# A change to a kernel

A Trainium2 kernel in raw Bass. Each change is traced through the code before it is run; then its result is given, and at the end why.

## The inputs

From the reference program:

~~~python
kernel_name = 'mk_vit_tower_d1_tok_img768_r4_e944db'
~~~

The reference program's inputs, by name, type and shape:

~~~text
x: float32 [64, 4, 96, 96]
L0_tok_ln1_g: float32 [4096]
L0_tok_ln1_b: float32 [4096]
L0_tok_W_proj: float32 [4096, 192]
L0_tok_b_proj: float32 [192]
L0_tok_ln2_g: float32 [192]
L0_tok_ln2_b: float32 [192]
L0_attn_theta: float32 [96]
L0_attn_W_combine: float32 [192, 96]
L0_ffn_router_w: float32 [8, 192]
L0_ffn_Wg: float32 [8, 768, 192]
L0_ffn_Wu: float32 [8, 768, 192]
L0_ffn_Wd: float32 [8, 192, 768]
~~~

## The kernel

This version passes the check below. Parts that the changes do not touch are left out, as marked.

~~~python
import math
from contextlib import ExitStack
import concourse.bass as bass
from concourse import mybir
def vit_tower(nc, x, ln1_g, ln1_b, w_proj, b_proj, ln2_g, ln2_b, theta, w_comb, router,
              w_exp, out, slot_x):
    f32 = mybir.dt.float32
    f16 = mybir.dt.float16
    bf16 = mybir.dt.bfloat16
    i32 = mybir.dt.int32
    u32 = mybir.dt.uint32
    ALU = mybir.AluOpType
    ACT = mybir.ActivationFunctionType
    AX = mybir.AxisListType.X
    TILES, P, KT, TOKX = x.shape
    TOK = TOKX - 1
    ONE_Q = TOK // 32 * 32
    D = w_proj.shape[1]
# ... lines 19 to 22 left out
    SPARE = 128
    NTOK = out.shape[0] - SPARE
    LAST = NTOK - (TILES - 1) * TOK
# ... lines 26 to 33 left out
    E, _, EW = w_exp.shape
# ... lines 35 to 39 left out
    CHUNK = P
    MORE = (2 * NTOK - 1) // CHUNK
    CHUNKS = E + MORE
    ROW = D + (P - D2) + 2
    NP = 8
    PW = EW // NP
    STAGES = 7
    NW = 8
    GROUPS = [(0, 2), (2, 4), (4, 5)]
    EPS = 1e-5
    BIG = 512.0
    MAGIC = 1.5 * 2.0 ** 23
    FULL_TURN = 6.283185
    TWO_PI_A = 6.28125
    TWO_PI_B = 2 * math.pi - TWO_PI_A
    RSQRT_SEED = float(0x5F1FFFF9)
    RSQRT_FIRST = 0.703952253
    RSQRT_BACK = (2.38924456, 3.0 / RSQRT_FIRST ** 2)
    RSQRT_GAIN = 0.5 * (1 + 3.2e-7) * RSQRT_FIRST ** 3
# ... lines 59 to 73 stand in the diff
        return splits_of(n, on_pool(n))
    def spread(ap, dim, n):
        shape = list(ap.shape)
        shape[dim] = n
        return ap.broadcast_to(shape)
    ctx = ExitStack()
    with ctx:
        def sb(name, shape, dt=f32):
            return ctx.enter_context(nc.sbuf_tensor(name, shape, dt))
        def sem(name):
            return ctx.enter_context(nc.semaphore(name))
        experts = sb("experts", [P, E * EW])
        flat = experts[:, :]
        hi_w = flat.bitcast(f16)
        lo_w = flat.bitcast(bf16)
        at = EARLY * EW
        gw = flat[:, at:at + KT * (D + 1)].rearrange("p (k d) -> p k d", k=KT)
        at += KT * (D + 1)
        xbuf = flat[:, at:at + 2 * KT * TOKX].rearrange("p (b k t) -> p b k t", b=2, k=KT)
        at += 2 * KT * TOKX
        GS = 4
        NG = KT // GS
        sq = flat[:, at:at + 2 * GS * TOK].rearrange("p (b k t) -> p b k t", b=2, k=GS)
        at += 2 * GS * TOK
        ssq2 = flat[:, at:at + 2 * GS * TOK].rearrange("p (b k t) -> p b k t", b=2, k=GS)
        at += 2 * GS * TOK
        def carve(size, dt=f32):
            nonlocal at
            at += size
            assert at <= E * EW
            return flat[:, at - size:at].bitcast(dt)
        diff = carve(P, i32)
        part = carve(TOK, i32)
# ... lines 107 to 113 stand in the diff
        home_i = carve(E, i32)
        away_i = carve(E, i32)
        wraw = flat[:, 2 * EW:2 * EW + KT * D].rearrange("p (k d) -> p k d", k=KT)
        stage = sb("stage", [P, STAGES, PW])
        gcol = sb("gcol", [P, KT])
        bcol = sb("bcol", [P, KT])
        ones = sb("ones", [P, P])
        share = sb("share", [P, 1])
        junk = sb("junk", [P, 8])
        ones_b = sb("ones_b", [P, P], bf16)
        ident = sb("ident", [P, P])
        ident_h = sb("ident_h", [P, P], f16)
        before = sb("before", [P, P], bf16)
        mask = sb("mask", [P, 2, TOK], f16)
        c_iota = sb("c_iota", [P, MORE, E])
        home = sb("home", [P, E])
        away = sb("away", [P, E])
        pow8 = sb("pow8", [P, MORE])
# ... lines 132 to 135 left out
        validi = sb("validi", [P, TILES], i32)
# ... lines 137 to 177 left out
        xs = sb("xs", [P, TILES, 2, ROW])
        top = sb("top", [P, TILES, 8])
        logit = sb("logit", [P, TILES, E])
        topi = sb("topi", [P, TILES, 8], u32)
# ... lines 182 to 192 left out
        base = sb("base", [P, E])
        posm = sb("posm", [P, 2, TILES, E])
        posf = sb("posf", [P, 2, TILES])
        posi = sb("posi", [P, 2, TILES], u32)
        cmp = sb("cmp", [P, MORE, E])
        cexp = sb("cexp", [P, MORE])
        word = sb("word", [P, 1])
        wordi = sb("wordi", [P, 1], i32)
        wboth = sb("wboth", [P, 3, TILES, E])
        meta = sb("meta", [P, TILES, E, 3], f16)
        slot_row = sb("slot_row", [P, E], u32)
# ... lines 204 to 210 left out
        xc = reuse_shared(4 * ROW).rearrange("p (j w) -> p j w", j=4)
        x1h = reuse_shared(2 * CHUNK, f16).rearrange("p (j k t) -> p j k t", j=2, k=2)
        x1l = reuse_shared(CHUNK, f16).rearrange("p (j t) -> p j t", j=2)
# ... lines 214 to 218 left out
        slot1 = sb("slot1", [P, CHUNK])
# ... lines 220 to 223 left out
        picks3 = late[:, TILES * PARTS:TILES * (PARTS + 3 * CHUNK)].rearrange("p (b t c) -> p b t c", b=3, t=TILES)
        picks1 = h0[:, :, :].rearrange("p t d -> p (t d)").bitcast(f16)[:, 0:TILES * CHUNK].rearrange("p (t c) -> p t c", t=TILES)
# ... lines 226 to 229 left out
        def pcol(b, off, n, rows=P):
            return ps[0:rows, b * BANK + off:b * BANK + off + n]
# ... lines 232 to 234 left out
            return 3 * BANK if t == 1 else t * 256
        def ssq_at(t):
            return (7 * BANK + 400 if t < 2 else t // 2 * BANK + 500) + t
        def in_group(g, off, n, rows):
            return ps[0:rows, g * BANK + off:g * BANK + off + n]
        LOGITS = BANK - 2 * E
        def embedded(t, off, width):
            return ps[0:TOK, emb_at(t) + off:emb_at(t) + off + width]
        SCRATCH = 468
        def scratch(g, n, off=0):
            return ps[0:TOK, g * BANK + SCRATCH + off:g * BANK + SCRATCH + off + n]
        w_in = [sem(f"w_in{j}") for j in range(NW)]
        first_in = [[sem(f"x{t}_in{j}") for j in range(NW)] for t in range(2)]
        x_in = [[sem(f"x_in{b}{q}") for q in range(XQ)] for b in range(2)]
        gain_in = sem("gain_in")
# ... lines 250 to 256 stand in the diff
        blank_out = sem("blank_out")
        pool_consts = sem("pool_consts")
        vec_consts = sem("vec_consts")
        gw_ready = sem("gw_ready")
        gw_scaled = sem("gw_scaled")
        csum_step = sem("csum_step")
        csum_ready = sem("csum_ready")
        c1_ready = sem("c1_ready")
        c_bcast = sem("c_bcast")
        sq_ready = sem("sq_ready")
        sq_used_pool = sem("sq_used_pool")
        sq_used_vec = sem("sq_used_vec")
        ssq_ready_pool = sem("ssq_ready_pool")
        ssq_done = sem("ssq_done")
        tok_step = sem("tok_step")
# ... lines 272 to 287 left out
        xs_ready = sem("xs_ready")
# ... lines 289 to 303 left out
        scattered = sem("scattered")
# ... lines 305 to 322 left out
        NSTEP = CHUNKS * STEPS
# ... lines 324 to 328 left out
        def wait_added(eng, t, j):
            if j >= 1:
                eng.wait_ge(sq_used_vec if vec_ssq(t) else sq_used_pool, (NG - 1) * (t // 2) + j)
        def squared(t, j):
            return 2 * j + t + 1 if t < 2 else NG * t + j + 1
        def term(t, j):
            return sq[:, t if t < 2 else j % 2]
        def wait_x(eng, t, j):
            if t < 2:
                eng.wait_ge(first_in[t][j], 16)
            else:
                eng.wait_ge(x_in[t % 2][j * XQ // NW], 16 * (t // 2))
        def wait_tok(eng, t, q=XQ - 1):
            eng.wait_ge(tok_step, 2 * q + t + 1 if t < 2 else XQ * t + q + 1)
        def wait_split(eng, n):
            for pool in (True, False):
# ... lines 345 to 360 stand in the diff
        @block.sync
        def _(sp):
            def load_x(t, q):
                ks = slice(q * KT // XQ, (q + 1) * KT // XQ)
                wait_tok(sp, t - 2, q)
                sp.wait_ge(sq_ready, squared(t - 2, (q + 1) * NG // XQ - 1))
                if t < 4:
                    sp.wait_ge(sq_ready, squared(1, (q + 1) * NG // XQ - 1))
                sp.dma_start(xbuf[:, t % 2, ks, :], x[t, :, ks, :]).then_inc(x_in[t % 2][q], 16)
            def load_w(j):
                ks = slice(j * KC, (j + 1) * KC)
                sp.dma_start(wraw[:, ks, :], wsrc[:, ks, :]).then_inc(w_in[j], 16)
            def load_pieces(n0, n1):
                for n in range(n0, n1):
                    e, j = divmod(n, NP)
                    k = n % STAGES
                    if n >= STAGES:
                        sp.wait_ge(split_pool if on_pool(n - STAGES) else split_vec, splits(n - STAGES))
                    sp.dma_start(stage[:, k, :], w_exp[e, :, j * PW:(j + 1) * PW]).then_inc(stage_in[k], 16)
            sp.dma_start(gcol[:, :], ln1_g).then_inc(gain_in, 16)
            sp.dma_start(bcol[:, :], ln1_b).then_inc(bias_in, 16)
            wsrc = w_proj.rearrange("(p k) d -> p k d", p=P)
            for j in range(NW):
                ks = slice(j * KC, (j + 1) * KC)
                load_w(j)
                for t in range(2):
                    sp.dma_start(xbuf[:, t, ks, :], x[t, :, ks, :]).then_inc(first_in[t][j], 16)
            for dst, src in ((theta_b, theta), (bproj_b, b_proj), (ln2g_b, ln2_g), (ln2b_b, ln2_b)):
                sp.dma_start(dst[:, :], spread(src.rearrange("(o n) -> o n", o=1), 0, P)).then_inc(consts_in, 16)
            sp.dma_start(wcomb[:, :], w_comb).then_inc(consts_in, 16)
            sp.dma_start(rt1[:, :], router[0:P, :]).then_inc(consts_in, 16)
            sp.dma_start(rt2[:, :], router[P:D, :]).then_inc(consts_in, 16)
            load_pieces(0, 2)
            load_x(2, 0)
            load_x(3, 0)
            load_pieces(2, 3)
            load_x(2, 1)
            load_x(3, 1)
            load_pieces(3, 4)
            load_x(2, 2)
            load_x(3, 2)
            load_pieces(4, 7)
            load_x(2, 3)
            load_x(3, 3)
            load_pieces(7, 9)
            load_x(4, 0)
            load_pieces(9, 11)
            load_x(4, 1)
            load_x(4, 2)
            load_pieces(11, 13)
# ... lines 411 to 418 stand in the diff
            sp.dma_start(slots[:, :, ROW - 2:ROW - 1].bitcast(i32), spare_row[:, :].rearrange("p (c o) -> p c o", o=1),
                         allow_slow_non_contiguous=True).then_inc(blank_out, 16)
            load_pieces(22, 44)
            sp.wait_ge(xn_ready, len(GROUPS))
# ... lines 423 to 440 stand in the diff
        def _(pool):
            steps = [0]
            def link(ins):
                steps[0] += 1
                ins.then_inc(pchain, 1)
                pool.wait_ge(pchain, steps[0])
            g = nc.gpsimd
            g.memset(ones[:, :], 1.0)
            g.memset(halfpi[:, :], math.pi / 2)
            g.memset(share[:, :], scaled_by(1.0) / KD)
            g.memset(blank[:, :], 0.0)
            g.memset(qv[:, :, :], 0.0)
            link(g.memset(den_sum[:, :, :], 0.0))
            for a in range(HA):
                g.memset(den_sum[:, a, a * DK:(a + 1) * DK], 1.0)
            g.memset(den_sum[:, 0, HA * DK:GROUP], 1.0)
            g.memset(cum[:, :, :], 0.0)
            for c in range(MORE):
                g.memset(pow8[:, c:c + 1], 8.0 ** c)
            link(g.iota(diff[:, :], pattern=[[-1, P]], base=0, channel_multiplier=1))
            for b in range(HB):
                r = slice(32 * b, 32 * b + 32)
                link(g.iota(part[r, :], pattern=[[0, TOK]], base=0, channel_multiplier=1))
                link(g.iota(imgd[r, :, :], pattern=[[1, IMGS], [0, SEQ]], base=0, channel_multiplier=-1))
            g.iota(e1_i[:, :], pattern=[[1, E]], base=1, channel_multiplier=0)
            g.iota(c_iota_i[:, :, :], pattern=[[1, MORE], [0, E]], base=0, channel_multiplier=0)
# ... lines 467 to 473 stand in the diff
                for j in range(j0, j1):
                    pool.wait_ge(sq_ready, squared(t, j))
                    g.tensor_tensor(acc, acc, term(t, j), ALU.add).then_inc(sq_used_pool, 1)
                    wait_added(pool, t, j)
                if j1 == NG:
                    g.tensor_tensor(acc[:, 0:2], acc[:, 0:2], acc[:, 2:4], ALU.add).then_inc(ssq_ready_pool, 1)
            def rests(n0, n1):
                for n in range(n0, n1):
                    if on_pool(n):
                        take_rest(pool, g, n)
            def low_parts(gr):
                t0, t1 = GROUPS[gr]
                pool.wait_ge(parts_high, gr + 1)
# ... lines 487 to 494 stand in the diff
            rests(1, 2)
            square_adds(0, 7, NG)
            rests(2, 3)
            square_adds(2, 1, 4)
            rests(3, 4)
            square_adds(2, 4, 5)
            rests(4, 5)
            square_adds(2, 5, NG)
            rests(5, 12)
            square_adds(4, 1, 3)
            rests(12, 14)
            g.tensor_copy(c_iota[:, :, :], c_iota_i[:, :, :])
# ... lines 507 to 536 stand in the diff
                    rows = TOK if t < TILES - 1 else LAST
                    pool.indirect_dma_start(
                        out=slot_x, out_offset=bass.IndirectOffsetOnAxis(ap=posi[0:rows, k, t:t + 1], axis=0),
# ... lines 540 to 550 stand in the diff
                    out=out, out_offset=bass.IndirectOffsetOnAxis(ap=rows, axis=0),
                    in_=yc[:, c % YB, :], in_offset=None, compute_op=ALU.add).then_inc(y_out[c % YB], 16)
            def expert_word():
                pool.wait_ge(ends_ready, 1)
                link(g.tensor_tensor(cmp[:, :, :], c_iota[:, :, :], spread(cum[:, 1:2, HALF:], 1, MORE), ALU.subtract))
                link(g.tensor_scalar(cmp[:, :, :], cmp[:, :, :], 0.0, None, ALU.is_ge))
                link(g.tensor_tensor(cmp[:, :, 0:4], cmp[:, :, 0:4], cmp[:, :, 4:8], ALU.add))
                link(g.tensor_tensor(cmp[:, :, 0:2], cmp[:, :, 0:2], cmp[:, :, 2:4], ALU.add))
                link(g.tensor_tensor(cexp[:, :], cmp[:, :, 0], cmp[:, :, 1], ALU.add))
                link(g.tensor_scalar(cexp[:, :], cexp[:, :], float(E - 1), None, ALU.min))
                link(g.tensor_tensor(cexp[:, :], cexp[:, :], pow8[:, :], ALU.mult))
                link(g.tensor_tensor(cexp[:, 0:4], cexp[:, 0:4], cexp[:, 4:8], ALU.add))
                link(g.tensor_tensor(cexp[:, 0:2], cexp[:, 0:2], cexp[:, 2:4], ALU.add))
                link(g.tensor_tensor(word[:, :], cexp[:, 0:1], cexp[:, 1:2], ALU.add))
                g.tensor_copy(wordi[:, :], word[:, :]).then_inc(word_ready, 1)
# ... lines 566 to 588 stand in the diff
            a = nc.scalar
            def squares(t, j0, j1):
                for j in range(j0, j1):
                    wait_x(sc, t, j)
                    if j == 0:
                        if t == 2:
                            sc.wait_ge(csum_ready, 1)
                        elif t > 2:
                            sc.wait_ge(ssq_done, 5 - t)
                    elif t < 2:
                        wait_added(sc, t, j - 1)
                    elif j > 2:
                        wait_added(sc, t, j - 2)
                    else:
                        wait_added(sc, j % 2 if t == 2 else t - 1, NG - 1 if t == 2 or j == 1 else NG - 2)
# ... lines 604 to 614 stand in the diff
                t0, t1 = GROUPS[gr]
                n = t1 - t0
                sc.wait_ge(angle_ready, gr + 2)
                a.activation(in_group(gr, n * Q, n * Q, TOK), in_group(gr, 0, n * Q, TOK), ACT.Sin,
                             bias=halfpi[0:TOK, 0:1], scale=-FULL_TURN).then_inc(cos_ready, 1)
            def repeat(gr, l):
                t0, t1 = GROUPS[gr]
                n = t1 - t0
                sc.wait_ge(halves_ready, 2 * gr + l + 1)
                if gr == 2 and l == 0:
                    sc.wait_ge(qT_done, 1)
                half = qhl[0:TOK, 0:n, :, l, :].rearrange("p t h d -> p (t h) d").rearrange("p h (o d) -> p h o d", o=1)
                one, two = (qab[0:TOK, side, t0 % SLOTS:t0 % SLOTS + n].rearrange("p t h r d -> p (t h) r d") for side in range(2))
                a.copy(one.rearrange("p h (o l) d -> p h o l d", o=2)[:, :, :, l, :], spread(half, 2, 2))
                last = a.copy(two[:, :, 2 * l:2 * l + 2, :], spread(half, 2, 2))
                if l:
                    last.then_inc(qab_ready, n)
            def turned(t):
                sc.wait_ge(qT_done, t + 1)
                if t:
                    sc.wait_ge(scores_done, t)
                a.copy(qabT[:, :, 0:TOK], ps_qT[:, 0:2 * HA * TP].rearrange("p (g t) -> p g t", t=TP)[:, :, 0:TOK]).then_inc(qT_ready, 1)
            def attend(t):
                sc.wait_ge(scores_done, t + 1)
                if t >= 2:
                    sc.wait_ge(pv_done, t - 1)
                elif t == 1:
                    sc.wait_ge(c_bcast, 1)
# ... lines 643 to 645 left out
            def rows(g):
                t0, t1 = GROUPS[g]
                n = t1 - t0
                sc.wait_ge(xnT_done, g + 1)
                if g:
                    sc.wait_ge(logits_done, g)
                a.copy(xnT[:, 0, 0:n, :], in_group(g, 0, n * TOK, P).rearrange("p (t c) -> p t c", t=n))
                a.copy(xnT[0:D2, 1, 0:n, :], in_group(g, 2 * TOK, n * TOK, D2).rearrange("p (t c) -> p t c", t=n)).then_inc(xnT_ready, 1)
            def parts_of(g):
                t0, t1 = GROUPS[g]
                sc.wait_ge(xn_ready, g + 1)
                a.copy(parts[0:TOK, t0:t1, 0:D], xs[0:TOK, t0:t1, 0, 0:D]).then_inc(parts_high, 1)
            def both_choices(g):
                t0, t1 = GROUPS[g]
                for k in range(2):
                    if k:
                        a.copy(xs[0:TOK, t0:t1, k, 0:D], xs[0:TOK, t0:t1, 0, 0:D])
                    last = a.copy(xs[0:TOK, t0:t1, k, D:ROW - 2], xs[0:TOK, t0:t1, 0, P:D])
                last.then_inc(xs_ready, 1)
            def table(n, func):
                a.activation(junk[:, n:n + 1], (halfpi if n else gcol)[:, 0:1], func)
            def scaled(j, h0, h1):
                sc.wait_ge(w_in[j], 16)
# ... lines 669 to 675 left out
            sc.wait_ge(gain_in, 16)
# ... lines 677 to 686 left out
            high_parts(0, 1)
            first_squares(5, 1, 6, 0)
            high_parts(1, 2)
            first_squares(6, 0, NG, 0)
            wait_tok(sc, 0)
            a.copy(c1_row, ps[ONE_Q:TOKX, emb_at(0):emb_at(0) + D]).then_inc(c1_ready, 1)
            high_parts(2, 3)
            squares(2, 0, 3)
            high_parts(3, 4)
            squares(2, 3, 5)
            high_parts(4, 6)
            squares(2, 5, 6)
            sc.wait_ge(pool_consts, 1)
            turn = ps[0:TOK, 4 * BANK:4 * BANK + Q]
            sc.wait_ge(angle_ready, 1)
            a.activation(turn, turn, ACT.Abs).then_inc(abs_done, 1)
            sc.wait_ge(abs_done, 1)
            a.activation(ctheta[0:TOK, :], turn, ACT.Sin, bias=halfpi[0:TOK, 0:1], scale=-1.0).then_inc(cos_ready, 1)
            high_parts(6, 7)
            squares(2, 6, NG)
            high_parts(7, 10)
            squares(3, 0, 1)
            high_parts(10, 11)
# ... lines 710 to 712 left out
            high_parts(11, 12)
# ... lines 714 to 719 left out
            high_parts(12, 14)
            table(1, ACT.Exp)
            squares(4, 2, 4)
            turned(0)
            high_parts(14, 15)
            squares(4, 4, 5)
            attend(0)
            squares(4, 5, 6)
            turned(1)
            high_parts(15, 16)
            table(2, ACT.Sin)
            squares(4, 6, 7)
            high_parts(16, 18)
            squares(4, 7, NG)
            cosine_of(1)
            table(3, ACT.Exp)
# ... lines 736 to 763 stand in the diff
            def silu(n):
                sc.wait_ge(gu_done, n + 1)
                if n >= 2:
                    sc.wait_ge(hid_ready, n - 1)
                a.activation(act[:, n % 2, :], pcol(n % 3, 0, BLK), ACT.Silu).then_inc(act_ready, 1)
            def hidden_high(n):
                if n < OWN:
                    sc.wait_ge(hid_ready, n + 1)
                    if n >= 2:
                        sc.wait_ge(down_step, n - 1)
                else:
                    sc.wait_ge(hidT_done, n - OWN + 1)
                a.copy(hh[:, n % 2], hid_at(n).rearrange("p (h t) -> p h t", h=HT)).then_inc(hh_ready, 1)
# ... lines 777 to 797 stand in the diff
                if n >= 1:
                    hidden_high(n - 1)
                if r == 1 and c + 1 < CHUNKS:
# ... lines 801 to 808 stand in the diff
        def _(dve):
            v = nc.vector
            steps = [0]
            def link(ins):
                steps[0] += 1
                ins.then_inc(vchain, 1)
                dve.wait_ge(vchain, steps[0])
            def rests(n0, n1):
                for n in range(n0, n1):
                    if not on_pool(n):
                        take_rest(dve, v, n)
            def begin(ins):
                steps[0] += 1
                ins.then_inc(vchain, 1)
# ... lines 823 to 831 left out
            def seed(t0, n, vv):
                return v.tensor_scalar(rs_seed[0:TOK, t0:t0 + n].bitcast(i32), vv.bitcast(i32), -0.5, RSQRT_SEED, ALU.mult, ALU.add)
# ... lines 834 to 862 left out
            def gains(j, h0=0):
                dve.wait_ge(w_in[j], 16)
                for h in range(h0, 2):
                    ks = slice(j * KC + 2 * h, j * KC + 2 * h + 2)
                    v.tensor_tensor(gw[:, ks, 0:D], wraw[:, ks, :], spread(gcol[:, ks].rearrange("p (k o) -> p k o", o=1), 2, D),
# ... lines 868 to 898 left out
            dve.wait_ge(pool_consts, 1)
# ... lines 900 to 912 left out
            v.tensor_scalar(spare_id[:, :], validi[:, 0:1], float(NTOK), None, ALU.add)
            v.tensor_scalar(row_no[:, :], validi[:, :], -float(NTOK), None, ALU.add)
            v.tensor_copy(e1[:, :], e1_i[:, :])
            link(v.tensor_scalar(valid[:, :], validi[:, :], float(NTOK), None, ALU.is_lt))
            v.tensor_scalar(slot1[:, :], diff[:, :], -1.0, own1[:, :], ALU.mult, ALU.add)
            v.tensor_scalar(pick_one, part[ONE_Q:TOKX, :], float(TOK - ONE_Q), None, ALU.is_equal)
            v.tensor_tensor(e_valid[:, :, :], spread(e1[:, :].rearrange("p (o e) -> p o e", o=1), 1, TILES),
                            spread(valid[:, :].rearrange("p (t o) -> p t o", o=1), 2, E), ALU.mult).then_inc(vec_consts, 1)
            dve.wait_ge(vec_consts, 1)
# ... lines 922 to 936 left out
            v.tensor_tensor(csum, csum, pcol(6, 0, D), ALU.add).then_inc(csum_ready, 1)
# ... lines 938 to 956 left out
            def first_norm(g):
# ... lines 958 to 960 left out
                dve.wait_ge(ssq_done, t1)
# ... lines 962 to 997 left out
            def queries(g):
# ... lines 999 to 1002 left out
                link(v.tensor_tensor(q, cosq, spread(ctheta[0:TOK, :].rearrange("p (o d) -> p o d", o=1), 1, n), ALU.mult))
                high, low = (qhl[0:TOK, 0:n, :, l, :].rearrange("p t h d -> p (t h) d") for l in range(2))
# ... lines 1005 to 1007 left out
                v.tensor_copy(high, qs).then_inc(halves_ready, 1)
                dve.wait_ge(halves_ready, 2 * g + 1)
                v.tensor_tensor(low, qs, high, ALU.subtract).then_inc(halves_ready, 1)
# ... lines 1011 to 1027 left out
            def choose(g):
# ... lines 1029 to 1042 left out
                v.tensor_tensor(first, e_valid[0:TOK, ts], spread(choice[:, :, 0:1], 2, E), ALU.is_equal)
                link(v.tensor_tensor(hot[0:TOK, 1, ts], e_valid[0:TOK, ts], spread(choice[:, :, 1:2], 2, E), ALU.is_equal))
# ... lines 1045 to 1057 left out
            values(1)
            first_norm(2)
            inverse_sums(0)
            weighed(0)
            second_norm(2)
            angles(2)
            inverse_sums(1)
            weighed(1)
            queries(2)
            values(2)
            normed(0, 2)
            inverse_sums(2)
            weighed(2)
            normed(2, 3)
            choose(0)
# ... lines 1073 to 1078 stand in the diff
                v.tensor_tensor(picks(c)[0:TOK], spread(slot1[0:TOK, :].rearrange("p (o c) -> p o c", o=1), 1, TILES),
                                spread(val_c, 2, CHUNK), ALU.is_equal).then_inc(picks_ready, 1)
            dve.wait_ge(ranks_done, 1)
            te = TILES * E
            ranks = pcol(6, 0, te).rearrange("p (t e) -> p t e", e=E)
            chosen = ps[0:TOK, 6 * BANK + te + E:6 * BANK + 2 * te + E].rearrange("p (t e) -> p t e", e=E)
            dve.wait_ge(either_ready, len(GROUPS))
            link(v.scalar_tensor_tensor(chosen, ranks[0:TOK], 1.0, either[0:TOK, 0:TILES, :], ALU.add, ALU.mult))
            pick(0, chosen[:, :, 0:1])
            v.tensor_copy(slot_val[0:TOK], chosen)
            pick(1, chosen[:, :, 1:2])
            dve.wait_ge(picks_ready, 2)
            dve.wait_ge(gexp_ready, 1)
            room = 6 * BANK + 128
            def beside(n, rows=TOK):
# ... lines 1094 to 1096 left out
                return ps[0:rows, room - n:room]
            def by_expert(w):
                return w.rearrange("p (t e) -> p t e", e=E)
            def over(w):
                return spread(w.rearrange("p (o e) -> p o e", o=1), 1, TILES)
            def along(w):
                return spread(w.rearrange("p (t o) -> p t o", o=1), 2, E)
# ... lines 1104 to 1109 left out
            v.tensor_scalar(far, near, float(CHUNK), None, ALU.is_ge)
# ... lines 1111 to 1113 left out
            link(v.tensor_scalar(fulls, counts, 1.0 / CHUNK, -1.0 / CHUNK - 0.5 + 0.5 / CHUNK, ALU.mult, ALU.add))
# ... lines 1115 to 1117 left out
            v.tensor_scalar(base[:, :], fulls, MAGIC, 0.0, ALU.subtract, ALU.max)
# ... lines 1119 to 1122 left out
            v.tensor_copy(xs[0:TOK, :, 0, ROW - 1:ROW].rearrange("p t o -> p (t o)"), share)
            v.tensor_copy(xs[0:TOK, :, 1, ROW - 1:ROW].rearrange("p t o -> p (t o)"), second)
# ... lines 1125 to 1133 left out
            link(v.tensor_tensor(fulls, ends, base[:, :], ALU.subtract))
            v.tensor_scalar(meta[0:TOK, :, :, 2], wboth[0:TOK, 0], 4096.0, None, ALU.mult).then_inc(meta_ready, 1)
            link(v.scalar_tensor_tensor(base[:, :], fulls, float(CHUNK), away[:, :], ALU.mult, ALU.add))
            link(v.tensor_tensor(far, far, over(base[0:TOK, :]), ALU.mult))
# ... lines 1138 to 1150 left out
                dst = hid_at(n) if n < OWN else hid[:, n % 2, :]
                v.tensor_tensor(dst, act[:, n % 2, :], pcol(n % 3, BLK, BLK), ALU.mult).then_inc(hid_ready, 1)
            def hidden_low(n):
                dve.wait_ge(hh_ready, n + 1)
                v.tensor_tensor(hl[:, n % 2], hid_at(n).rearrange("p (h t) -> p h t", h=HT), hh[:, n % 2],
                                ALU.subtract).then_inc(hidT_ready, 1)
            def rows_low(c):
                dve.wait_ge(xh_ready, c + 1)
                v.tensor_tensor(x1l[:, c % 2, :], pcol(7, 0, CHUNK), x1h[:, c % 2, 0, :], ALU.subtract)
                v.tensor_tensor(x1h[D2:P, c % 2, 1, :], ps[D2:P, 7 * BANK + CHUNK:7 * BANK + 2 * CHUNK], x1h[D2:P, c % 2, 1, :],
                                ALU.subtract).then_inc(xcT_ready, 1)
            def slot_facts(c):
                dve.wait_ge(xcT_done, c + 3)
                dve.wait_ge(xcT_ready, c + 3)
                facts = pcol(7, 3 * CHUNK, 3)
# ... lines 1166 to 1188 stand in the diff
            mm = nc.tensor.matmul
            tr = nc.tensor.transpose
            def embed(t, k0, k1):
                m = TOKX if t == 0 else TOK
                dst = ps[0:m, emb_at(t):emb_at(t) + D + 1]
                for k in range(k0, k1):
                    j = k // KC
                    if k % KC == 0 and (t < 2 or j % 2 == 0):
                        wait_x(pe, t, j)
                    if t == 0 and k % 2 == 0:
                        h = k % KC // 2
                        if j % 2 == 0:
                            pe.wait_ge(gw_ready, j + h + 1)
                        elif j < NW - 1 or h == 0:
                            pe.wait_ge(gw_scaled, j + h)
# ... lines 1204 to 1208 left out
            def square_sum(t):
# ... lines 1210 to 1215 left out
                last.then_inc(ssq_done, 1)
            def keep_busy(bank, n):
                for _ in range(n):
                    mm(pcol(bank, 0, BANK), ones_b[:, :], spread(ones_b[:, :].rearrange("p (o c) -> p o c", o=1), 1, BANK // P), start=True, stop=True)
# ... lines 1220 to 1229 left out
            def scores(t):
# ... lines 1231 to 1233 left out
                for b in range(HB):
                    r = slice(32 * b, 32 * b + 32)
                    dst = ps[0:TOK, (3 + b) * BANK:(3 + b) * BANK + HA * TOK]
                    mm(dst, mask[r, 0, :], spread(mask[r, 1:2, :], 1, HA), start=True, stop=False)
# ... lines 1238 to 1280 left out
            pe.wait_ge(pool_consts, 1)
            square_sum(0)
            pe.wait_ge(c1_ready, 1)
            pe.wait_ge(csum_ready, 1)
            pe.wait_ge(vec_consts, 1)
# ... lines 1286 to 1327 left out
            keep_busy(4, 1)
            route(2)
            keep_busy(4, 7)
            pe.wait_ge(either_ready, len(GROUPS))
            mm(pcol(6, 0, (TILES + 1) * E), before[:, :], either[:, :, :].rearrange("p t e -> p (t e)"), start=True, stop=False)
            for t in range(TILES):
                last = mm(pcol(6, (t + 1) * E, (TILES - t) * E), ones_b[:, :], spread(either[:, t:t + 1, :], 1, TILES - t),
                          start=False, stop=t == TILES - 1)
            last.then_inc(ranks_done, 1)
            keep_busy(5, 3)
            def seat(c):
                for t in range(TILES):
                    rows = TOK if t < TILES - 1 else LAST
                    mm(pcol(7, 3 * CHUNK, 3), picks(c)[0:rows, t, :], meta[0:rows, t, c, :], start=t == 0, stop=t == TILES - 1)
# ... lines 1342 to 1353 stand in the diff
                        for t in range(TILES):
                            rows = TOK if t < TILES - 1 else LAST
                            last = mm(pcol(7, part_n * CHUNK, CHUNK), parts[0:rows, t, part_n * P:(part_n + 1) * P], picks(c)[0:rows, t, :],
                                      start=t == 0, stop=t == TILES - 1)
# ... lines 1358 to 1364 stand in the diff
            keep_busy(5, 1)
            word_reg = pe.alloc_register("chunk_word")
            offs = [pe.alloc_register(f"expert_off{k}") for k in range(2)]
            TOP = 8 ** MORE - 1
            def offset(c):
                return c * 2 * EW if c < E else pe.snap(offs[c % 2], min_val=0, max_val=(E - 1) * 2 * EW)
            def part_w(which, off, col, n):
                w = hi_w if which == 0 else lo_w
                if isinstance(off, int):
                    at = off + which * EW + col
                    return w[:, at:at + n]
                return w[:, bass.ds(off + (which * EW + col), n)]
            def gate_up(n, off):
                c, r = divmod(n, STEPS)
# ... lines 1379 to 1381 left out
                if c < E:
                    for j in range(2 * HT):
                        dst = pcol(n % 3, j * P, CHUNK)
# ... lines 1385 to 1419 left out
            for n in range(NSTEP):
                c, r = divmod(n, STEPS)
                if r == 0:
                    if c < E:
                        wait_split(pe, NP * (c + 1) - 1)
# ... lines 1425 to 1427 left out
                    if c >= E:
                        w0 = pe.snap(word_reg, min_val=0, max_val=TOP)
                        pe.reg_mov(offs[c % 2], ((w0 >> (3 * (c - E))) & 7) * (2 * EW))
# ... lines 1431 to 1434 left out
                if r == 1 and c + 1 < CHUNKS:
# ... lines 1436 to 1438 left out
            down(NSTEP - 2, offset(CHUNKS - 1))
            turn_hidden(NSTEP - 1)
            down(NSTEP - 1, offset(CHUNKS - 1))
def kernel(x, L0_tok_ln1_g, L0_tok_ln1_b, L0_tok_W_proj, L0_tok_b_proj, L0_tok_ln2_g, L0_tok_ln2_b,
# ... lines 1443 to 1446 left out
    P, PATCH, SEQ, IMGS, TILES, BLK = 128, 32, 9, 13, 5, 256
# ... lines 1448 to 1458 left out
    E, HID, D = Wg.shape
# ... lines 1460 to 1462 left out
    w_exp = np.concatenate([gu[:, :P], np.concatenate([gu[:, P:], gu[:, P:]], axis=1), wd], axis=2)
# ... lines 1464 to 1466 left out
    ins = {
# ... lines 1468 to 1472 left out
        "router": np.asarray(L0_ffn_router_w).T, "w_exp": w_exp,
# ... lines 1474 to 1480 left out
    args.append(nc.dram_tensor("slot_x", (chunks * P, 2 * P + 2), mybir.dt.float32, kind="Internal").ap())
# ... lines 1482 to 1484 left out
~~~

## The check

Each version is built for the chip and then run in the instruction-level simulator with its race detector on. The run must end, and the outputs must be finite and agree with the reference within bounds. A version can fail by a data race, a semaphore race, a deadlock, NaN or inf, wrong values, a read of memory that it has not written, or a refusal by the build. The simulator fills memory that was never written with NaN and refuses most reads of bytes that still belong to an earlier tile.

## Change 1, to the kernel above

~~~diff
--- before.py
+++ after.py
@@ -59,15 +59,13 @@
     EARLY = 4
     YB = 4
     PB = 4
-    POOL_PIECES = 42
-    LATE_PIECES = (50,53,56,59,62,63)
-    STORED = 5
-    ACT_EXPERTS = 3
+    VEC_PIECES = (30, 41, 43, 46, 48, 50, 52, 53, 55, 57, 58, 60, 61, 62)
     XQ = 4
     def scaled_by(times):
         return 1.0 / (RSQRT_GAIN * times) ** 2
     def on_pool(n):
-        return n < POOL_PIECES or n in LATE_PIECES
+        return n not in VEC_PIECES
+    VEC_AT = VEC_PIECES[1:]
     def splits_of(n, pool):
         return sum(on_pool(i) == pool for i in range(n + 1))
     def splits(n):
@@ -107,7 +105,7 @@
         imgd = carve(TOK, i32).rearrange("p (i r) -> p i r", i=IMGS)
         mask_f = carve(3 * TOK).rearrange("p (a t) -> p a t", a=3)
         blank = carve(ROW)
-        spare_row = carve(CHUNKS - STORED, i32)
+        spare_row = carve(MORE, i32)
         theta_b = carve(Q)
         e1_i = carve(E, i32)
         c_iota_i = carve(MORE * E, i32).rearrange("p (c e) -> p c e", e=E)
@@ -250,7 +248,6 @@
         bias_in = sem("bias_in")
         consts_in = sem("consts_in")
         stage_in = [sem(f"stage_in{j}") for j in range(STAGES)]
-        high_in = [sem(f"high_in{j}") for j in range(ACT_EXPERTS, E)]
         hi_done = sem("hi_done")
         split_vec = sem("split_vec")
         split_pool = sem("split_pool")
@@ -345,16 +342,12 @@
                 if count := splits_of(n, pool):
                     eng.wait_ge(split_pool if pool else split_vec, count)
         def wait_rows(eng, c):
-            d = c - STORED
+            d = c - E
             eng.wait_ge(xc_in[d % 4], 16 * (d // 4 + 1))
         def take_rest(eng, ops, n):
             e, j = divmod(n, NP)
             to = 2 * e * EW + j * PW
-            if e < ACT_EXPERTS:
-                eng.wait_ge(hi_done, n + 1)
-            else:
-                eng.wait_ge(high_in[e - ACT_EXPERTS], 16)
-                eng.wait_ge(stage_in[n % STAGES], 16 * (n // STAGES + 1))
+            eng.wait_ge(hi_done, n + 1)
             ops.tensor_tensor(lo_w[:, to + EW:to + EW + PW], stage[:, n % STAGES, :], hi_w[:, to:to + PW],
                               ALU.subtract).then_inc(split_pool if on_pool(n) else split_vec, 1)
         block = ctx.enter_context(nc.Block())
@@ -411,8 +404,8 @@
             load_x(4, 3)
             load_pieces(13, 15)
             sp.wait_ge(pool_consts, 1)
-            slots = slot_x.rearrange("(c p) w -> p c w", p=CHUNK)[:, STORED:CHUNKS, :]
-            sp.dma_start(slots[:, :, 0:ROW], spread(blank[:, :].rearrange("p (o w) -> p o w", o=1), 1, CHUNKS - STORED)).then_inc(blank_out, 16)
+            slots = slot_x.rearrange("(c p) w -> p c w", p=CHUNK)[:, E:CHUNKS, :]
+            sp.dma_start(slots[:, :, 0:ROW], spread(blank[:, :].rearrange("p (o w) -> p o w", o=1), 1, MORE)).then_inc(blank_out, 16)
             sp.dma_start(out[NTOK:NTOK + SPARE, :], blank[0:SPARE, 0:D]).then_inc(blank_out, 16)
             load_pieces(15, 22)
             sp.wait_ge(blank_out, 32)
@@ -423,18 +416,13 @@
             for a, n, rows in ((0, TILES - 1, TOK), (TILES - 1, 1, LAST)):
                 sp.dma_start(out[a * TOK:a * TOK + n * rows, :].rearrange("(t p) d -> p t d", p=rows),
                              h1[0:rows, a:a + n, :]).then_inc(out_base, 16)
-            load_pieces(44, 57)
-            def load_rows(c):
-                d = c - STORED
+            load_pieces(44, NP * E)
+            sp.wait_ge(scattered, 16 * 2 * TILES)
+            for c in range(E, CHUNKS):
+                d = c - E
                 if d >= 4:
                     sp.wait_ge(y_out[(c - 4) % YB], 16 * ((c - 4) // YB + 1))
                 sp.dma_start(xc[:, d % 4, :], slot_x[c * CHUNK:(c + 1) * CHUNK, :]).then_inc(xc_in[d % 4], 16)
-            sp.wait_ge(scattered, 16 * 2 * TILES)
-            for c in range(STORED, STORED + 4):
-                load_rows(c)
-            load_pieces(57, NP * E)
-            for c in range(STORED + 4, CHUNKS):
-                load_rows(c)
             for j in range(YB):
                 sp.wait_ge(y_out[j], 16 * (CHUNKS // YB))
         @block.gpsimd
@@ -467,7 +455,7 @@
             g.iota(home_i[:, :], pattern=[[CHUNK, E]], base=0, channel_multiplier=0)
             g.iota(away_i[:, :], pattern=[[-CHUNK, E]], base=(E - 1) * CHUNK, channel_multiplier=0)
             g.iota(validi[:, :], pattern=[[TOK, TILES]], base=0, channel_multiplier=1)
-            g.iota(spare_row[:, :], pattern=[[0, CHUNKS - STORED]], base=NTOK, channel_multiplier=1).then_inc(pool_consts, 1)
+            g.iota(spare_row[:, :], pattern=[[0, MORE]], base=NTOK, channel_multiplier=1).then_inc(pool_consts, 1)
             pool.wait_ge(pool_consts, 1)
             def square_adds(t, j0, j1):
                 acc = ssq(t)
@@ -487,8 +475,6 @@
                 g.tensor_tensor(parts[0:TOK, t0:t1, D:P + P], xs[0:TOK, t0:t1, 0, P:D], parts[0:TOK, t0:t1, P:D], ALU.subtract)
                 g.tensor_tensor(parts[0:TOK, t0:t1, P + P:], xs[0:TOK, t0:t1, 0, 0:P], parts[0:TOK, t0:t1, 0:P],
                                 ALU.subtract).then_inc(parts_ready, 1)
-            def high_by_dma(e):
-                pool.dma_start(hi_w[:, 2 * e * EW:2 * e * EW + EW], w_exp[e, :, :]).then_inc(high_in[e - ACT_EXPERTS], 16)
             square_adds(0, 1, 6)
             rests(0, 1)
             square_adds(0, 6, 7)
@@ -507,30 +493,20 @@
             g.tensor_copy(home[:, :], home_i[:, :])
             link(g.tensor_copy(away[:, :], away_i[:, :]))
             square_adds(4, 3, 4)
-            pool.wait_ge(csum_ready, 1)
-            for e in range(ACT_EXPERTS, EARLY):
-                high_by_dma(e)
             rests(14, 15)
             square_adds(4, 4, 6)
             rests(15, 16)
             square_adds(4, 6, NG)
-            rests(16, 17)
-            wait_tok(pool, TILES - 1)
-            pool.wait_ge(ssq_done, TILES)
-            pool.wait_ge(blank_out, 48)
-            pool.wait_ge(vec_consts, 1)
-            for e in range(EARLY, E):
-                high_by_dma(e)
-            rests(17, 24)
+            rests(16, 24)
             for t in range(TILES):
                 for k in range(2):
                     g.iota(xs[:, t, k, ROW - 2:ROW - 1].bitcast(i32), pattern=[[0, 1]], base=t * TOK, channel_multiplier=1)
             rests(24, 30)
             low_parts(0)
             low_parts(1)
-            rests(30, 31)
+            rests(30, 32)
             low_parts(2)
-            rests(31, POOL_PIECES)
+            rests(32, 46)
             def scatter_rows(n0, n1):
                 for n in range(n0, n1):
                     t, k = divmod(n, 2)
@@ -540,11 +516,11 @@
                         in_=xs[0:rows, t, k, :], in_offset=None).then_inc(scattered, 16)
             def add_out(c):
                 pool.wait_ge(y_ready, c + 1)
-                if c < STORED:
+                if c < E:
                     rows = slot_row[:, c:c + 1]
                 else:
                     wait_rows(pool, c)
-                    rows = xc[:, (c - STORED) % 4, ROW - 2:ROW - 1].bitcast(u32)
+                    rows = xc[:, (c - E) % 4, ROW - 2:ROW - 1].bitcast(u32)
                 if c:
                     pool.wait_ge(y_out[(c - 1) % YB], 16 * ((c - 1) // YB + 1))
                 pool.indirect_dma_start(
@@ -566,23 +542,30 @@
             pool.wait_ge(blank_out, 48)
             pool.wait_ge(slots_ready, 1)
             pool.wait_ge(xs_ready, 1)
-            scatter_rows(0, 4)
-            pool.wait_ge(xs_ready, 2)
-            scatter_rows(4, 8)
+            scatter_rows(0, 1)
+            rests(46, 48)
+            scatter_rows(1, 2)
+            rests(48, 50)
+            scatter_rows(2, 4)
             pool.wait_ge(out_base, 32)
             add_out(0)
+            rests(50, 52)
+            pool.wait_ge(xs_ready, 2)
+            scatter_rows(4, 5)
+            rests(52, 55)
+            scatter_rows(5, 6)
+            add_out(1)
+            rests(55, 57)
+            scatter_rows(6, 7)
+            rests(57, 60)
+            add_out(2)
+            scatter_rows(7, 8)
+            rests(60, NP * E)
             pool.wait_ge(xs_ready, len(GROUPS))
+            add_out(3)
             scatter_rows(8, 10)
-            add_out(1)
-            rests(LATE_PIECES[0], LATE_PIECES[1])
-            add_out(2)
-            rests(LATE_PIECES[1], LATE_PIECES[3])
-            add_out(3)
-            rests(LATE_PIECES[3], LATE_PIECES[5])
-            add_out(4)
-            rests(LATE_PIECES[5], NP * E)
             expert_word()
-            for c in range(5, CHUNKS):
+            for c in range(4, CHUNKS):
                 add_out(c)
         @block.scalar
         def _(sc):
@@ -604,11 +587,16 @@
                     dst = ssq(t) if j == 0 else term(t, j)
                     a.activation(dst, xbuf[:, t % 2, j * GS:(j + 1) * GS, 0:TOK], ACT.Square).then_inc(sq_ready, 1)
             def high_parts(n0, n1):
-                for n in range(n0, min(n1, ACT_EXPERTS * NP)):
+                for n in range(n0, n1):
                     e, j = divmod(n, NP)
                     to = 2 * e * EW + j * PW
                     if n == NP * 2:
                         sc.wait_ge(csum_ready, 1)
+                    if n == NP * EARLY:
+                        wait_tok(sc, TILES - 1)
+                        sc.wait_ge(ssq_done, TILES)
+                        sc.wait_ge(blank_out, 48)
+                        sc.wait_ge(vec_consts, 1)
                     sc.wait_ge(stage_in[n % STAGES], 16 * (n // STAGES + 1))
                     a.copy(hi_w[:, to:to + PW], stage[:, n % STAGES, :]).then_inc(hi_done, 1)
             def cosine_of(gr):
@@ -736,28 +724,36 @@
             attend(1)
             repeat(1, 0)
             repeat(1, 1)
-            high_parts(18, 21)
+            high_parts(18, 19)
             turned(2)
             attend(2)
             turned(3)
-            high_parts(21, 22)
+            high_parts(19, 20)
             attend(3)
             table(4, ACT.Sin)
-            high_parts(22, 23)
+            high_parts(20, 21)
             cosine_of(2)
             table(5, ACT.Exp)
             repeat(2, 0)
             repeat(2, 1)
-            high_parts(23, 24)
+            high_parts(21, 22)
             turned(4)
+            high_parts(22, 23)
             attend(4)
+            high_parts(23, 25)
             parts_of(0)
+            high_parts(25, 26)
             parts_of(1)
+            high_parts(26, 27)
             rows(0)
+            high_parts(27, 28)
             rows(1)
+            high_parts(28, 29)
             rows(2)
             parts_of(2)
+            high_parts(29, 32)
             both_choices(0)
+            high_parts(32, 34)
             sc.wait_ge(gap_ready, 1)
             a.activation(gexp[0:TOK, :], gap[0:TOK, :], ACT.Exp).then_inc(gexp_ready, 1)
             table(6, ACT.Silu)
@@ -777,21 +773,23 @@
             def rows_high(c):
                 sc.wait_ge(xcT_done, c + 1)
                 a.copy(x1h[:, c % 2], pcol(7, 0, 2 * CHUNK).rearrange("p (k t) -> p k t", k=2)).then_inc(xh_ready, 1)
-                if c < STORED:
+                if c < E:
                     a.copy(x1l[:, c % 2, :], pcol(7, 2 * CHUNK, CHUNK)).then_inc(xcT_ready, 1)
             def finish(c):
                 sc.wait_ge(down_step, (c + 1) * STEPS)
-                if c < STORED:
+                if c < E:
                     sc.wait_ge(meta_read, c + 1)
                     w = slot_w[:, 0, c:c + 1]
                 else:
                     wait_rows(sc, c)
-                    w = xc[:, (c - STORED) % 4, ROW - 1:ROW]
+                    w = xc[:, (c - E) % 4, ROW - 1:ROW]
                 if c >= YB:
                     sc.wait_ge(y_out[c % YB], 16 * (c // YB))
                 a.activation(yc[:, c % YB, :], pcol(Y_BANKS[c % 2], 0, D), ACT.Copy, scale=w).then_inc(y_ready, 1)
+            high_parts(34, 37)
             rows_high(0)
-            both_choices(1)
+            high_parts(37, 38)
+            high = 38
             for n in range(NSTEP):
                 c, r = divmod(n, STEPS)
                 silu(n)
@@ -801,8 +799,12 @@
                     rows_high(c + 1)
                 if r == 2 and c:
                     finish(c - 1)
-                if n == 2:
-                    both_choices(2)
+                for _ in range(1 if n >= 4 and r == 1 else 2):
+                    if high < NP * E:
+                        high_parts(high, high + 1)
+                        high += 1
+                if n in (1, 3):
+                    both_choices(n // 2 + 1)
             hidden_high(NSTEP - 1)
             finish(CHUNKS - 1)
         @block.vector
@@ -1073,6 +1075,7 @@
             choose(1)
             choose(2)
             v.tensor_tensor(gap[0:TOK, :], top[0:TOK, :, 1], top[0:TOK, :, 0], ALU.subtract).then_inc(gap_ready, 1)
+            rests(30, 31)
             def pick(c, val_c):
                 if c >= PB:
                     dve.wait_ge(xcT_done, c - PB + 3)
@@ -1166,23 +1169,19 @@
                 v.tensor_scalar(slot_row[:, c:c + 1], facts[:, 0:1], spare_id[:, 0:1], None, ALU.add)
                 link(v.tensor_copy(slot_w[:, 1, c:c + 1], facts[:, 1:2]))
                 v.scalar_tensor_tensor(slot_w[:, 0, c:c + 1], facts[:, 2:3], 1.0 / 4096, slot_w[:, 1, c:c + 1], ALU.mult, ALU.add).then_inc(meta_read, 1)
-            mine = [n for n in range(NP * E) if not on_pool(n)]
-            rests(mine[0], mine[1] + 1)
-            done = 2
             for n in range(NSTEP):
                 c, r = divmod(n, STEPS)
                 gate(n)
                 if n >= 1:
                     hidden_low(n - 1)
-                if r == 1 and STORED <= c + 1 < CHUNKS:
+                if r == 1 and E <= c + 1 < CHUNKS:
                     rows_low(c + 1)
-                if r == 1 and c + 2 < STORED:
+                if r == 1 and c + 2 < E:
                     pick(c + 2, slot_val[0:TOK, :, c + 2:c + 3])
-                if r == 2 and 1 <= c <= STORED:
+                if r == 2 and 1 <= c <= E:
                     slot_facts(c - 1)
-                if done < len(mine):
-                    take_rest(dve, v, mine[done])
-                    done += 1
+                if n < len(VEC_AT):
+                    rests(VEC_AT[n], VEC_AT[n] + 1)
             hidden_low(NSTEP - 1)
         @block.tensor
         def _(pe):
@@ -1342,12 +1341,12 @@
             def turn_rows(c):
                 if c:
                     pe.wait_ge(xcT_ready, c)
-                if 3 <= c <= STORED + 2:
+                if 3 <= c <= E + 2:
                     pe.wait_ge(meta_read, c - 2)
-                if 0 <= c - 2 < STORED:
+                if 0 <= c - 2 < E:
                     pe.wait_ge(meta_ready, 1)
                     seat(c - 2)
-                if c < STORED:
+                if c < E:
                     pe.wait_ge(picks_ready, c + 1)
                     pe.wait_ge(parts_ready, len(GROUPS))
                     for part_n in range(3):
@@ -1358,7 +1357,7 @@
                     last.then_inc(xcT_done, 1)
                 else:
                     wait_rows(pe, c)
-                    d = c - STORED
+                    d = c - E
                     tr(pcol(7, 0, CHUNK), xc[:, d % 4, 0:P], ident[:, :])
                     tr(pcol(7, CHUNK, CHUNK), xc[:, d % 4, P:P + CHUNK], ident[:, :]).then_inc(xcT_done, 1)
             turn_rows(0)
~~~

### Trace

1. The diff in order, no judgement.
   - Constants: `POOL_PIECES`, `LATE_PIECES`, `STORED`, `ACT_EXPERTS` go. `VEC_PIECES` (14 numbers) and `VEC_AT` (the last 13) arrive. `on_pool` follows them.
   - `spare_row` shrinks to `MORE` columns.
   - `high_in` semaphores go.
   - `wait_rows`, `take_rest`: offset `E` instead of `STORED`; every rest waits on `hi_done`.
   - Sync: `slots` covers `E:CHUNKS`; the row loads stand after all pieces.
   - Pool: `high_by_dma` and its waits go; rests interleave with scatters and `add_out`.
   - Scalar: `high_parts` handles all 64 pieces, with a new wait at `NP * EARLY`; the step loop issues one or two pieces per step.
   - Vector: `rests(30, 31)` before the picks; one `VEC_AT` piece per step.
   - Tensor: `STORED` becomes `E` in `turn_rows`.

2. Sizes. The old last piece is 63 and `NP = 8`, so `E = 8` fits `NP * E = 64`. `spare_row` with `MORE` columns matches the blank region, since `CHUNKS = E + MORE`. The DMA into `slots[:, :, ROW-2:ROW-1]` therefore has equal counts on both sides. `slot_row` is `[P, E]` and `add_out` reads column c only for c < E. These shapes agree.

3. Do the waits that went with `high_by_dma` survive? Removed: `csum_ready` before expert 3; `wait_tok`, `ssq_done`, `blank_out` 48 and `vec_consts` before experts 4 and up. `high_parts` waits `csum_ready` at n = 16 and gains the four others at `if n == NP * EARLY`, n = 32. Low halves come only after `eng.wait_ge(hi_done, n + 1)`, so the writes into the early area remain behind those waits. Closed.

4. Are chunks 5 to 7 fed without `slot_x`? `pick(c + 2, ...)` runs for c + 2 < E, `seat(c - 2)` for c - 2 < 8, and `slot_facts(c - 1)` for c up to 8, giving chunks 0 to 7. `meta` has E columns. The names line up; the picks ring is guarded by `xcT_done, c - PB + 3`. Closed on the printed lines.

5. Before the step loop: can the ring of 7 stages stall? Piece k is loaded after piece k - 7 is split. Scalar's `high_parts(23, 25)` needs splits 16 and 17, done in Pool's `rests(16, 24)`, which needs high pieces only through 23. Pool's `rests(24, 30)` then `low_parts(0)` needs high 29, issued after `rows(2)` and `parts_of(2)`; neither of those needs a low part. Vector's `rests(30, 31)` needs `hi_done` 31, from `high_parts(29, 32)`, which stands before the scalar wait on `gap_ready`; that increment already precedes `rests(30, 31)`. Piece 37 needs split 30, which Vector has given. No cycle here.

6. The step loop, scalar side. `high = 38`. Each trip runs `silu(n)`, then `if n >= 1: hidden_high(n - 1)`, then `rows_high` or `finish`, then pieces. Trip n = 0 yields 38, 39; n = 1 yields 40, 41; n = 2 yields 42, 43; n = 3 yields 44, 45. Trip n = 4 is the first that yields 46, whether `STEPS` makes that trip's count one or two. So `hi_done` is 46 after trip 3 and reaches 47 only in trip 4. The calls before the loop are contiguous up to 38, one increment per piece.

7. The step loop, vector side. `VEC_AT` is (41, 43, 46, 48, 50, 52, 53, 55, 57, 58, 60, 61, 62). Each trip runs `gate(n)`, `hidden_low(n - 1)`, the row work, then `rests(VEC_AT[n], VEC_AT[n] + 1)`. Trip 0 waits `hi_done` 42, trip 1 waits 44, trip 2 waits 47.
   - Trip 0: 42 comes at scalar trip 1, whose `hidden_high(0)` waits `hid_ready` 1. `gate(0)` has already given that. It passes.
   - Trip 1: 44 comes at scalar trip 2, whose `hidden_high(1)` waits `hid_ready` 2. `gate(1)` precedes the rest. It passes.
   - Trip 2: 47 comes at scalar trip 4, a lag of two.

8. Question: can scalar trip 4 reach its piece while Vector stands in trip 2? `silu(4)` waits `hid_ready` n - 1 = 3, which `gate(2)` supplies. Next is `hidden_high(3)`: for n < OWN, `sc.wait_ge(hid_ready, n + 1)`, that is 4. The fourth increment is in `gate(3)`: `.then_inc(hid_ready, 1)`, one per step. `gate(3)` is in vector trip 3, behind `rests(46, 47)` of trip 2. Vector waits for `hi_done` 47; Scalar must get `hid_ready` 4 before it can issue the copy that gives it. Both wait on their own queue, and the Trainium skill states the ScalarE and VectorE queues to be strict FIFO, so nothing overtakes.

9. Could another route break the circle? `hi_done` is incremented only in `high_parts`, as printed. OWN stands in a line left out; if it were 3 or less, `hidden_high(3)` would wait `hidT_done` instead, from a PE transpose of `hid[:, n % 2]` that `gate(3)` must write first. The printed `if c < E` transposed form of `gate_up` fits an OWN covering all first chunks. Pool cannot help either: piece 46 is in `VEC_PIECES`, and a Pool split does not raise `hi_done`. The circle closes on every schedule.

10. Later trips, briefly. Trip 3 wants 48, yielded no earlier than scalar trip 4. With `STEPS` 3 it comes at trip 5, again two ahead. Pool stops too: `rests(46, 48)` needs `hi_done` 48 for piece 47. Sync's wait on `scattered` then cannot be met.

11. Weighing. Shapes, fed chunks and the overlay waits hold. The stop in step 8 does not depend on timing: Vector at step 2 holds back the gate for step 3 while Scalar at step 4 needs that gate before high piece 46. It is met early in the expert loop, before any output of the experts. The forecast is that the engines wait on each other for ever.

Verdict before the run: it deadlocks (chance of passing: 5 in 100).

### Result

The version deadlocked.

~~~text
DeadlockException: Deadlock detected!
simulate(): machine quiescent with 42 timeline(s) still parked — deadlock:
  core 0 I-1012: parked on SemWait { wait: SyncWait { sync_type: semaphore, id: 202, ant_name: Some("hid_ready"), wait_mode: sem_ge_imm, wait_value: Some(4), wait_reg: None }, receive_overhead_ns: 4 }
  core 0 I-1995: parked on SemWait { wait: SyncWait { sync_type: semaphore, id: 142, ant_name: Some("hi_done"), wait_mode: sem_ge_imm, wait_value: Some(47), wait_reg: None }, receive_overhead_ns: 7 }
  core 0 I-237: parked on SemWait { wait: SyncWait { sync_type: semaphore, id: 143, ant_name: Some("split_vec"), wait_mode: sem_ge_imm, wait_value: Some(4), wait_reg: None }, receive_overhead_ns: 0 }
  core 0 I-3101: parked on SemWait { wait: SyncWait { sync_type: semaphore, id: 206, ant_name: Some("hidT_ready"), wait_mode: sem_ge_imm, wait_value: Some(3), wait_reg: None }, receive_overhead_ns: 29 }
[cut]
~~~

## Trying a fix

Step 8 found this circle: the Vector rest parked on `hi_done` 47, and Scalar's `hidden_high(3)` parked on `hid_ready` 4. The message is cut. Moving each `VEC_AT` piece three steps later keeps both engines' piece counts and mends the later pieces of step 10 too.

~~~diff
--- before.py
+++ after.py
@@ -1181,6 +1181,6 @@
                 if r == 2 and 1 <= c <= E:
                     slot_facts(c - 1)
-                if n < len(VEC_AT):
-                    rests(VEC_AT[n], VEC_AT[n] + 1)
+                if 0 <= n - 3 < len(VEC_AT):
+                    rests(VEC_AT[n - 3], VEC_AT[n - 3] + 1)
             hidden_low(NSTEP - 1)
         @block.tensor
~~~

With `STEPS` likely 3, Scalar's trips 2, 4, 8, 11 and 14 end at `hi_done` 44, 47, 54, 59 and 64. Each moved rest then needs copies from its own trip or earlier; 52 is tightest, at step 8. Piece 55 is split at step 10 and 62 at step 15, before chunks 6 and 7 need them. The seven-stage ring and Pool's order also close. A race over reused memory, or left-out PE order, remains the risk; passing is likely. Chance of passing: 83 in 100.

The patched version passed the check.

The run confirms that the patched version ends within the check's bounds; it was not run on a chip. The patch cures the order itself. It leaves steps 0 to 2 without a rest, though 41 and 43 could have stayed. "52 is tightest, at step 8" is not so: piece 57 at step 11 also needs a copy from its own trip. `STEPS` 3 was a guess at a left-out line.

## Why change 1 failed

A copy that Scalar queues behind a gate cannot feed a rest that Vector queues ahead of that gate. Before the change the loop's rests waited on `high_in` and `stage_in`, both raised by DMAs, and on no copy of Scalar's loop. A chip would hang too (not run): the Trainium skill's PSUM page makes ScalarE and VectorE queues strict FIFO.

The trace in hindsight. The forecast was right. Step 8 decided it, on the counts of steps 6 and 7. Step 9 left OWN open, since its line is left out, and guessed from `if c < E`; the parked wait for the fourth gate, while piece 46 is not yet copied, matches `hidden_high(3)` on the n < OWN branch, which settles it. Step 10 can be made tighter: Scalar's trip 4 copies at most pieces 46 and 47, so piece 48 comes in trip 5 without the assumed `STEPS` of 3. Sync does not even reach its wait on `scattered`: the parked wait for `split_vec` 4 fits the load of piece 53, inside `load_pieces(44, NP * E)`, which needs the split of piece 46.

To carry over. When work copied by one engine's step loop is consumed in another's, tabulate per trip which piece is produced and which is awaited, and every wait ahead of the copy: here Vector's trip m may await at most what Scalar issues in trip m + 1, because Scalar's trip m + 2 first needs `gate(m + 1)`, and only what trip m issues where Scalar's trip m + 1 first runs a `finish` that waits for the `meta_read` of Vector's trip m + 1.
